# Output layer-norm of the graph layer: rows of `t` centred before the second product, variance by a ones matmul, gamma folded in across partitions

A Trainium2 kernel in raw Bass, reviewed for correctness before it was run.

## The reference

~~~python
import numpy as np
import jax
import jax.numpy as jnp
def _softmax(x, axis=-1):
    return jax.nn.softmax(x, axis=axis)
def _gelu(x):
    return jax.nn.gelu(x, approximate=True)
def _silu(x):
    return jax.nn.silu(x)
def _sigmoid(x):
    return jax.nn.sigmoid(x)
def _layernorm(x, axis=-1, eps=1e-05):
    m = jnp.mean(x, axis=axis, keepdims=True)
    v = jnp.var(x, axis=axis, keepdims=True)
    return (x - m) / jnp.sqrt(v + eps)
def _scatter_add(tgt, idx, src, axis=0):
    return tgt.at[idx].add(src)
def _segment_sum(src, seg, n):
    return jax.ops.segment_sum(src, seg, n)
kernel_name = 'mk_adj_preln_d1_adj_r2_351932'
def setup_inputs(seed: int=0):
    np.random.seed(seed)
    _w = jnp.asarray
    def _rec_inputs():
        import jax
        import jax.numpy as jnp
        _gk = jax.random.key(seed)
        x = 0.0001732 + 1 * jax.random.normal(jax.random.fold_in(_gk, 1), (5120, 64), jnp.float32)
        _w = (1.0 + jnp.arange(5120, dtype=jnp.float32)) ** (-0.5)
        _w = _w / _w.mean()
        _pij = jnp.clip(0.00078125 * _w[:, None] * _w[None, :], 0.0, 1.0)
        _a = jax.random.uniform(jax.random.fold_in(_gk, 2), (5120, 5120)) < _pij
        _af = _a.astype(jnp.float32)
        _af = _af * jax.random.uniform(jax.random.fold_in(_gk, 3), (5120, 5120), jnp.float32, 0.05, 0.02)
        adj = _af
        return (x, adj)
    x, adj = _rec_inputs()
    def _L0_gnn_setup():
        import jax, jax.numpy as jnp
        import numpy as np
        N_USERS = 2048
        N_ITEMS = 3072
        EMB = 64
        LN_EPS = 1e-05
        key = jax.random.key(seed)
        ks = jax.random.split(key, 10)
        N = N_USERS + N_ITEMS
        ego = jax.random.normal(ks[0], (N, EMB), jnp.float32)
        adj = (jax.random.uniform(ks[1], (N, N), jnp.float32) < 0.01).astype(jnp.float32) * 0.02
        xav = float(np.sqrt(6.0 / (EMB + EMB)))
        W_u = jax.random.uniform(ks[2], (EMB, EMB), jnp.float32, -xav, xav)
        W_i = jax.random.uniform(ks[3], (EMB, EMB), jnp.float32, -xav, xav)
        diag_u = jax.random.uniform(ks[4], (N_USERS,), jnp.float32, 0.99, 1.01)
        diag_i = jax.random.uniform(ks[5], (N_ITEMS,), jnp.float32, 0.99, 1.01)
        par_u = jax.random.uniform(ks[6], (2,), jnp.float32, 0.0, 0.99)
        par_i = jax.random.uniform(ks[7], (2,), jnp.float32, 0.0, 0.99)
        ln_gamma = jnp.ones((EMB,), jnp.float32)
        ln_beta = jnp.zeros((EMB,), jnp.float32)
        return {'ego_embeddings': ego, 'adj': adj, 'W_u': W_u, 'diag_u': diag_u, 'par_u': par_u, 'W_i': W_i, 'diag_i': diag_i, 'par_i': par_i, 'ln_gamma': ln_gamma, 'ln_beta': ln_beta}
    _L0_gnn_all = _L0_gnn_setup()
    _L0_gnn_in = {k: v for k, v in _L0_gnn_all.items() if k in ('W_u', 'diag_u', 'par_u', 'W_i', 'diag_i', 'par_i', 'ln_gamma', 'ln_beta')}
    del _L0_gnn_all
    return {'x': x, 'adj': adj, 'L0_gnn_W_u': _L0_gnn_in['W_u'], 'L0_gnn_diag_u': _L0_gnn_in['diag_u'], 'L0_gnn_par_u': _L0_gnn_in['par_u'], 'L0_gnn_W_i': _L0_gnn_in['W_i'], 'L0_gnn_diag_i': _L0_gnn_in['diag_i'], 'L0_gnn_par_i': _L0_gnn_in['par_i'], 'L0_gnn_ln_gamma': _L0_gnn_in['ln_gamma'], 'L0_gnn_ln_beta': _L0_gnn_in['ln_beta']}
def reference(x, adj, L0_gnn_W_u, L0_gnn_diag_u, L0_gnn_par_u, L0_gnn_W_i, L0_gnn_diag_i, L0_gnn_par_i, L0_gnn_ln_gamma, L0_gnn_ln_beta):
    import jax
    import jax.numpy as jnp
    def _L0_gnn_ref(ego_embeddings, adj, W_u, diag_u, par_u, W_i, diag_i, par_i, ln_gamma, ln_beta):
        import jax, jax.numpy as jnp
        import numpy as np
        N_USERS = 2048
        N_ITEMS = 3072
        EMB = 64
        LN_EPS = 1e-05
        nu = diag_u.shape[0]
        res = ego_embeddings
        ego_u = ego_embeddings[:nu]
        ego_i = ego_embeddings[nu:]
        u = par_u[0] * par_u[1] * (diag_u[:, None] * ego_u @ W_u) + ego_u
        i = par_i[0] * par_i[1] * (diag_i[:, None] * ego_i @ W_i) + ego_i
        e = jnp.concatenate([u, i], axis=0)
        h = adj @ (adj.T @ e)
        mu = jnp.mean(h, axis=-1, keepdims=True)
        var = jnp.var(h, axis=-1, keepdims=True)
        out = (h - mu) * jax.lax.rsqrt(var + LN_EPS) * ln_gamma + ln_beta + res
        return out
    h = jnp.maximum(_layernorm(x, axis=-1), 0.0)
    x = x + _L0_gnn_ref(h, adj, L0_gnn_W_u, L0_gnn_diag_u, L0_gnn_par_u, L0_gnn_W_i, L0_gnn_diag_i, L0_gnn_par_i, L0_gnn_ln_gamma, L0_gnn_ln_beta)
    return x
_drawn_inputs = setup_inputs
def setup_inputs(seed=0):
    import zlib
    import numpy as np
    out = dict(_drawn_inputs(seed))
    spreads = {'L0_gnn_ln_gamma': (1.0, 0.2), 'L0_gnn_ln_beta': (0.0, 0.1)}
    factors = {'L0_gnn_diag_u': 8.0, 'L0_gnn_W_i': 2.924, 'L0_gnn_diag_i': 8.0}
    for name, (base, spread) in spreads.items():
        noise = np.random.default_rng([zlib.crc32(name.encode()), seed]).standard_normal(out[name].shape)
        drawn = base * np.exp(spread * noise) if base else spread * noise
        out[name] = jnp.asarray(drawn.astype(out[name].dtype))
    for name, factor in factors.items():
        out[name] = (out[name] * factor).astype(out[name].dtype)
    return out
~~~

## The kernel before

This version passed the check below.

~~~python
import itertools
from contextlib import ExitStack
import concourse.bass as bass
from concourse import mybir
P = 128
N = 5120
D = 64
N_USERS = 2048
Q = 32
QUADRANTS = P // Q
ROWS = 1024
GROUPS = N // ROWS
GT = ROWS // P
HALF = GT // 2
WIDE = 256
PANELS = N // WIDE
LAST = PANELS - 1
BLOCKS = WIDE // P
STRIPS = WIDE // Q
TURNED = GROUPS - 1
LOADED = GROUPS - 1
TILES = N // P
USER_GROUPS = N_USERS // ROWS
BANK = 512
GAMMA = TILES + 4
SMALL = GAMMA + 2 * D + 2 * P
UNITS = ((0, 4), (4, 8), (8, 16), (16, 24), (24, 32), (32, 40))
LATER = len(UNITS)
WARM = 4
LN_EPS = 1e-5
F32 = mybir.dt.float32
ALU = mybir.AluOpType
ACT = mybir.ActivationFunctionType
AX = mybir.AxisListType
def gnn_layer(nc, x, small, adj_rows, adj_cols, out):
    ctx = ExitStack()
    with ctx:
        def sb(name, shape):
            return ctx.enter_context(nc.sbuf_tensor(name, shape, F32))
        def ps(name, shape):
            return ctx.enter_context(nc.psum_tensor(name, shape, F32))
        def sem(name):
            return ctx.enter_context(nc.semaphore(name))
        natural = sb("natural", [P, 2, GROUPS, GT, WIDE])
        strips = sb("strips", [P, 2, STRIPS, TURNED, GT, Q])
        cols = sb("cols", [P, 2, 2, BLOCKS, BANK])
        xs = sb("xs", [P, TILES, D])
        e = sb("e", [P, TILES, D])
        ident = sb("ident", [P, P])
        centre = sb("centre", [P, P])
        smalls = sb("smalls", [P, SMALL])
        diag_s = smalls[:, 0:TILES]
        par = smalls[:, TILES:TILES + 4].rearrange("p (n v) -> p n v", n=2)
        gamma_s = smalls[:, GAMMA:GAMMA + D]
        beta_s = smalls[:, GAMMA + D:GAMMA + 2 * D]
        wdiag = smalls[:, GAMMA + 2 * D:SMALL].rearrange("p (n c) -> p n c", n=2)
        eps = sb("eps", [P, 1])
        idle = sb("idle", [P, 1])
        centred = sb("centred", [P, HALF, GT, D])
        squares = sb("squares", [P, 2, GT, D])
        scaled = sb("scaled", [P, 2, GT, D])
        h_in = strips[:, 1].rearrange("p c m t i -> p (c m t i)")[:, 0:TILES * D].rearrange("p (t d) -> p t d", d=D)
        total = sb("total", [P, 2, GT])
        var = sb("var", [P, 2, GT])
        rstd = sb("rstd", [P, 2, GT])
        rstd_diag = sb("rstd_diag", [P, 2, GT])
        across = sb("across", [P, 2, BANK])
        h_across = natural[:, 0, 0].rearrange("p t c -> p (t c)").rearrange("p (m k q i) -> p m k q i", m=TURNED,
                                                                            k=HALF, q=QUADRANTS)
        t_high = sb("t_high", [D, WIDE])
        t_sum = sb("t_sum", [D, WIDE])
        t = centred.rearrange("p a (b u) d -> p a b u d", b=BLOCKS)
        h_acc = ps("h_acc", [P, GROUPS, BANK])
        t_acc = ps("t_acc", [P, 2, BANK])
        s_x = [sem(f"s_x{u}") for u in range(LATER)]
        s_small = sem("s_small")
        s_natural = [[sem(f"s_natural{a}{m}") for m in range(GROUPS)] for a in range(2)]
        s_cols = [sem(f"s_cols{a}") for a in range(2)]
        s_eps = sem("s_eps")
        s_idle = sem("s_idle")
        s_zero = sem("s_zero")
        s_ident = sem("s_ident")
        s_centre_part = sem("s_centre_part")
        s_centre = sem("s_centre")
        s_scale = sem("s_scale")
        s_total = sem("s_total")
        s_centred = sem("s_centred")
        s_squares = sem("s_squares")
        s_var = sem("s_var")
        s_std = sem("s_std")
        s_rstd = sem("s_rstd")
        s_rstd_diag = sem("s_rstd_diag")
        s_h = sem("s_h")
        s_turned = sem("s_turned")
        s_positive = sem("s_positive")
        s_dhw = sem("s_dhw")
        s_e_part = sem("s_e_part")
        s_e = sem("s_e")
        s_res_part = sem("s_res_part")
        s_res = sem("s_res")
        s_first = sem("s_first")
        s_strips = sem("s_strips")
        s_t_high = sem("s_t_high")
        s_t_sum = sem("s_t_sum")
        s_t_part = sem("s_t_part")
        s_t = sem("s_t")
        s_loaded_done = sem("s_loaded_done")
        s_strips_done = sem("s_strips_done")
        s_strips_last = sem("s_strips_last")
        s_o_low = sem("s_o_low")
        s_o_high = sem("s_o_high")
        s_o_loaded = sem("s_o_loaded")
        s_o_centred = sem("s_o_centred")
        s_o_gamma = sem("s_o_gamma")
        s_o_scaled = sem("s_o_scaled")
        s_o_added = sem("s_o_added")
        s_o_done = sem("s_o_done")
        s_out = sem("s_out")
        def middle_steps(eng, step):
            with eng.Fori(1, PANELS // 2 - 1) as i:
                step(2 * i, 0, i)
                step(2 * i + 1, 1, i)
            step(LAST - 1, 0, LAST // 2)
        def firsts(g, m):
            return GROUPS * g + m + 1
        def firsts_0(g, m):
            if g == 0:
                return (1, 3, 5, 6, 7)[m]
            return (2, 4, 8, 9, 10)[m]
        def out_bank(m):
            return (t_acc[:, 0], t_acc[:, 1], h_acc[:, 0], h_acc[:, 1], h_acc[:, 2])[m]
        def strips_across(half, q):
            return (h_across[:, 2 * half:2 * half + 2, :, q:q + 2].rearrange("p m k q i -> p q (m k) i"),
                    h_acc[:, q:q + 2, 2 * P * half:2 * P * (half + 1)].rearrange("p q (k i) -> p q k i", i=Q))
        def rows_of(m):
            return slice(GT * m, GT * (m + 1))
        def unit(u):
            return slice(*UNITS[u])
        def of(buffer, u):
            lo, hi = UNITS[u]
            return buffer[:, u % 2, 0:hi - lo]
        def unit_bank(u):
            lo, hi = UNITS[u]
            return h_acc[:, u % GROUPS, 0:(hi - lo) * D]
        def centred_of(u):
            lo, hi = UNITS[u]
            at = lo // GT % HALF
            return centred[:, at, lo % GT:lo % GT + hi - lo]
        def by_tile(v):
            return v.unsqueeze(2).to_broadcast([P, v.shape[1], D])
        block = ctx.enter_context(nc.Block())
        @block.sync
        def _(sp):
            def load_x(u):
                sp.dma_start(xs[:, unit(u), :], x[:, unit(u), :]).then_inc(s_x[u], 16)
            def load_natural(g, m):
                sp.dma_start(natural[:, g % 2, m].rearrange("p t c -> p (t c)"),
                             adj_rows[g, m]).then_inc(s_natural[g % 2][m], 16)
            def load_cols(g):
                sp.dma_start(cols[:, g % 2].rearrange("p s b c -> p (s b c)"),
                             adj_cols[g]).then_inc(s_cols[g % 2], 16)
            load_x(0)
            sp.dma_start(smalls[:], small).then_inc(s_small, 16)
            load_natural(0, 0)
            load_x(3)
            load_natural(1, 0)
            load_x(4)
            load_x(5)
            for m in (1, 2):
                for g in range(2):
                    load_natural(g, m)
            for g in range(2):
                for m in (3, 4):
                    load_natural(g, m)
            load_cols(0)
            for g in range(2, PANELS):
                for m in range(GROUPS):
                    sp.wait_ge(s_first, firsts_0(g - 2, m) if g < 4 else firsts(g - 2, m))
                    if m < TURNED:
                        sp.wait_ge(s_strips, TURNED * (g - 2) + m + 1)
                    load_natural(g, m)
                if g == 2:
                    load_cols(1)
                sp.wait_ge(s_loaded_done, g - 1)
                load_cols(g)
            for m in range(GROUPS):
                if m < LOADED:
                    sp.wait_ge(s_o_added, m + 1)
                else:
                    sp.wait_ge(s_o_done, 1)
                sp.dma_start(out[:, rows_of(m), :], xs[:, rows_of(m), :]).then_inc(s_out, 16)
            sp.wait_ge(s_out, 16 * GROUPS)
        @block.gpsimd
        def _(pool):
            nc.gpsimd.memset(eps[:], LN_EPS).then_inc(s_eps, 1)
            nc.gpsimd.memset(scaled[:, 0], 0.0).then_inc(s_idle, 1)
            nc.gpsimd.memset(ident[:], 0.0).then_inc(s_zero, 1)
            pool.wait_ge(s_zero, 1)
            nc.gpsimd.affine_select(out=ident[:], in_=ident[:], compare_op=ALU.not_equal, fill=1.0, base=0,
                                    pattern=[[-1, P]], channel_multiplier=1).then_inc(s_ident, 1)
            nc.gpsimd.memset(centre[:], 0.0).then_inc(s_zero, 1)
            pool.wait_ge(s_small, 16)
            for n, (lo, hi) in enumerate(((0, N_USERS // P), (N_USERS // P, TILES))):
                nc.gpsimd.tensor_scalar(diag_s[:, lo:hi], diag_s[:, lo:hi], par[:, n, 0:1], par[:, n, 1:2],
                                        ALU.mult, ALU.mult).then_inc(s_scale, 1)
            for m in range(GROUPS):
                pool.wait_ge(s_e, LATER)
                nc.gpsimd.tensor_tensor(xs[:, rows_of(m), :], xs[:, rows_of(m), :], h_in[:, rows_of(m), :],
                                        ALU.add).then_inc(s_res_part, 1)
            for m in range(GROUPS):
                pool.wait_ge(s_res_part, m + 1)
                nc.gpsimd.tensor_tensor(xs[:, rows_of(m), :], xs[:, rows_of(m), :],
                                        beta_s.unsqueeze(1).to_broadcast([P, GT, D]),
                                        ALU.add).then_inc(s_res, 1)
            pool.wait_ge(s_zero, 2)
            pool.wait_ge(s_res, GROUPS)
            for d in range(2):
                half = slice(D * d, D * (d + 1))
                nc.gpsimd.memset(centre[half, half], -1.0 / D).then_inc(s_centre_part, 1)
            pool.wait_ge(s_centre_part, 2)
            nc.gpsimd.affine_select(out=centre[:], in_=centre[:], compare_op=ALU.not_equal, fill=1.0 - 1.0 / D,
                                    base=0, pattern=[[-1, P]], channel_multiplier=1).then_inc(s_centre, 1)
            for m in range(LOADED):
                pool.wait_ge(s_o_scaled, m + 1)
                nc.gpsimd.tensor_tensor(xs[:, rows_of(m), :], scaled[:, m % 2], xs[:, rows_of(m), :],
                                        ALU.add).then_inc(s_o_added, 1)
        @block.scalar
        def _(act):
            for u in (1, 2):
                act.dma_start(xs[:, unit(u), :], x[:, unit(u), :]).then_inc(s_x[u], 16)
            act.wait_ge(s_eps, 1)
            nc.scalar.activation(idle[:], eps[:], ACT.Sqrt)
            def square(u):
                act.wait_ge(s_centred, u + 1)
                if u >= 2:
                    act.wait_ge(s_var, u - 1)
                nc.scalar.activation(of(squares, u), centred_of(u), ACT.Square).then_inc(s_squares, 1)
            def std(n, tiles=GT):
                act.wait_ge(s_var, n + 1)
                nc.scalar.activation(var[:, n % 2, 0:tiles], var[:, n % 2, 0:tiles], ACT.Sqrt, bias=eps[:],
                                     scale=1.0 / D).then_inc(s_std, 1)
            def positive(u):
                act.wait_ge(s_turned, u + 1)
                if u >= 2:
                    act.wait_ge(s_dhw, u - 1)
                lo, hi = UNITS[u]
                nc.scalar.activation(across[:, u % 2, 0:(hi - lo) * D], unit_bank(u),
                                     ACT.Relu).then_inc(s_positive, 1)
            def layer_input(u):
                act.wait_ge(s_rstd, u + 1)
                for n, k in enumerate(range(*UNITS[u])):
                    last = nc.scalar.activation(h_in[:, k], centred_of(u)[:, n], ACT.Relu,
                                                scale=rstd[:, u % 2, n:n + 1])
                last.then_inc(s_h, 1)
            def keep_t_high(g, a, done):
                act.wait_ge(s_first, done)
                if not (isinstance(g, int) and g == 0):
                    act.wait_ge(s_t_sum, g)
                nc.scalar.copy(t_high[:], t_acc[D:2 * D, a, 0:WIDE]).then_inc(s_t_high, 1)
            def spread_t(g, a):
                act.wait_ge(s_t_part, g + 1)
                for q in range(1, QUADRANTS):
                    part = t[Q * q:Q * (q + 1), a]
                    nc.scalar.copy(part[:, :, 0:QUADRANTS - q], t[0:Q, a, :, q:QUADRANTS])
                    last = nc.scalar.copy(part[:, :, QUADRANTS - q:QUADRANTS], t[0:Q, a, :, 0:q])
                last.then_inc(s_t, 1)
            def step(g, a, half):
                keep_t_high(g, a, firsts(g, GROUPS - 1))
                spread_t(g, a)
            square(0)
            positive(0)
            std(0, 4)
            square(1)
            layer_input(0)
            positive(1)
            std(1, 4)
            square(2)
            positive(2)
            layer_input(1)
            square(3)
            std(2)
            std(3)
            positive(3)
            square(4)
            layer_input(2)
            positive(4)
            std(4)
            layer_input(3)
            square(5)
            positive(5)
            std(5)
            layer_input(4)
            layer_input(5)
            for g in range(2):
                keep_t_high(g, g, firsts_0(g, GROUPS - 1))
                spread_t(g, g)
            middle_steps(act, step)
            step(LAST, LAST % 2, LAST // 2)
            def square_out(m):
                n = LATER + m
                act.wait_ge(s_o_centred, m + 1)
                act.wait_ge(s_var, n - 1)
                nc.scalar.activation(squares[:, n % 2], out_bank(m).rearrange("p (k d) -> p k d", d=D),
                                     ACT.Square).then_inc(s_squares, 1)
                std(n)
            act.wait_ge(s_strips_last, 1)
            for half in range(2):
                nc.scalar.copy(*strips_across(half, 0)).then_inc(s_o_low, 1)
            square_out(0)
            square_out(1)
            act.wait_ge(s_loaded_done, PANELS)
            nc.scalar.copy(across[:, 0], h_acc[:, LOADED]).then_inc(s_o_loaded, 1)
            for m in range(2, GROUPS):
                square_out(m)
        @block.vector
        def _(dve):
            def row_sums(u):
                dve.wait_ge(s_x[u], 16)
                nc.vector.tensor_reduce(of(total, u), xs[:, unit(u), :], AX.X, ALU.add).then_inc(s_total, 1)
            def centre_rows(u):
                dve.wait_ge(s_total, u + 1)
                if u == LATER - 1:
                    dve.wait_ge(s_h, 2)
                nc.vector.scalar_tensor_tensor(centred_of(u), by_tile(of(total, u)), -1.0 / D, xs[:, unit(u), :],
                                               ALU.mult, ALU.add).then_inc(s_centred, 1)
            def sum_squares(n, tiles=GT):
                dve.wait_ge(s_squares, n + 1)
                nc.vector.tensor_reduce(var[:, n % 2, 0:tiles], squares[:, n % 2, 0:tiles], AX.X,
                                        ALU.add).then_inc(s_var, 1)
            def inverse_deviation(n, tiles=GT):
                dve.wait_ge(s_std, n + 1)
                if 2 <= n < LATER:
                    dve.wait_ge(s_h, n - 1)
                nc.vector.reciprocal(rstd[:, n % 2, 0:tiles], var[:, n % 2, 0:tiles]).then_inc(s_rstd, 1)
                dve.wait_ge(s_rstd, n + 1)
                return by_tile(rstd[:, n % 2, 0:tiles])
            def scale_by_diag(u):
                if u == 0:
                    dve.wait_ge(s_scale, 2)
                nc.vector.tensor_tensor(of(rstd_diag, u), of(rstd, u), diag_s[:, unit(u)],
                                        ALU.mult).then_inc(s_rstd_diag, 1)
            def embed_part(u):
                dve.wait_ge(s_rstd_diag, u + 1)
                dve.wait_ge(s_dhw, u + 1)
                nc.vector.tensor_tensor(e[:, unit(u), :], unit_bank(u).rearrange("p (k d) -> p k d", d=D),
                                        by_tile(of(rstd_diag, u)), ALU.mult).then_inc(s_e_part, 1)
            def embed(u):
                dve.wait_ge(s_e_part, u + 1)
                dve.wait_ge(s_h, u + 1)
                nc.vector.tensor_tensor(e[:, unit(u), :], e[:, unit(u), :], h_in[:, unit(u), :],
                                        ALU.add).then_inc(s_e, 1)
            def turn_strips(g, a, half, m):
                dve.wait_ge(s_natural[a][m], 16 * (half + 1))
                if isinstance(g, int) and g == 1 and m == 0:
                    dve.wait_ge(s_res_part, GROUPS)
                if not (isinstance(g, int) and g < 2):
                    dve.wait_ge(s_strips_done, g - 1)
                nc.vector.transpose(strips[:, a, :, m].rearrange("p c t i -> p t c i"),
                                    natural[:, a, m].rearrange("p t (c j) -> p t c j", j=Q)).then_inc(s_strips, 1)
            def keep_t(g, a):
                dve.wait_ge(s_t_high, g + 1)
                if not (isinstance(g, int) and g == 0):
                    dve.wait_ge(s_t_part, g)
                nc.vector.tensor_tensor(t_sum[:], t_acc[0:D, a, 0:WIDE], t_high[:], ALU.add).then_inc(s_t_sum, 1)
                dve.wait_ge(s_t_sum, g + 1)
                for d in range(D // Q):
                    last = nc.vector.transpose(t[0:Q, a, :, :, Q * d:Q * (d + 1)],
                                               t_sum[Q * d:Q * (d + 1), :].rearrange("p (b u j) -> p b u j", b=BLOCKS,
                                                                                     j=Q))
                last.then_inc(s_t_part, 1)
            def step(g, a, half):
                for m in range(TURNED):
                    turn_strips(g, a, half, m)
                keep_t(g, a)
            def deviation(u):
                inverse_deviation(u, UNITS[u][1] - UNITS[u][0])
            row_sums(0)
            centre_rows(0)
            row_sums(1)
            sum_squares(0, 4)
            centre_rows(1)
            deviation(0)
            row_sums(2)
            sum_squares(1, 4)
            scale_by_diag(0)
            centre_rows(2)
            embed_part(0)
            deviation(1)
            embed(0)
            row_sums(3)
            centre_rows(3)
            scale_by_diag(1)
            sum_squares(2)
            sum_squares(3)
            embed_part(1)
            embed(1)
            row_sums(4)
            centre_rows(4)
            deviation(2)
            scale_by_diag(2)
            deviation(3)
            embed_part(2)
            row_sums(5)
            sum_squares(4)
            embed(2)
            scale_by_diag(3)
            centre_rows(5)
            deviation(4)
            embed_part(3)
            scale_by_diag(4)
            embed(3)
            sum_squares(5)
            turn_strips(0, 0, 0, 0)
            deviation(5)
            embed_part(4)
            scale_by_diag(5)
            embed(4)
            embed_part(5)
            embed(5)
            turn_strips(0, 0, 0, 1)
            keep_t(0, 0)
            turn_strips(0, 0, 0, 2)
            turn_strips(0, 0, 0, 3)
            for m in range(TURNED):
                turn_strips(1, 1, 0, m)
            keep_t(1, 1)
            middle_steps(dve, step)
            step(LAST, LAST % 2, LAST // 2)
            dve.wait_ge(s_strips_last, 1)
            for half in range(2):
                nc.vector.tensor_copy(*strips_across(half, 2)).then_inc(s_o_high, 1)
            gamma_rows = gamma_s.unsqueeze(1).to_broadcast([P, GT, D])
            for m in range(GROUPS):
                sum_squares(LATER + m)
                if m >= 2:
                    dve.wait_ge(s_o_added, m - 1)
                nc.vector.tensor_tensor(scaled[:, m % 2], out_bank(m).rearrange("p (k d) -> p k d", d=D),
                                        gamma_rows, ALU.mult).then_inc(s_o_gamma, 1)
                r = inverse_deviation(LATER + m)
                dve.wait_ge(s_o_gamma, m + 1)
                nc.vector.tensor_tensor(scaled[:, m % 2], scaled[:, m % 2], r, ALU.mult).then_inc(s_o_scaled, 1)
            dve.wait_ge(s_o_scaled, GROUPS)
            dve.wait_ge(s_res, GROUPS)
            nc.vector.tensor_tensor(xs[:, rows_of(LOADED), :], scaled[:, LOADED % 2], xs[:, rows_of(LOADED), :],
                                    ALU.add).then_inc(s_o_done, 1)
        @block.tensor
        def _(pe):
            def warm(rounds):
                for _ in range(rounds):
                    for s in range(2):
                        nc.tensor.matmul(t_acc[D * s:D * (s + 1), 1, 0:WIDE], scaled[:, 0, 0, :],
                                         scaled[:, 0, 0:HALF, :], start=True, stop=True)
            def turn_unit(u):
                if u == 0:
                    pe.wait_ge(s_ident, 1)
                pe.wait_ge(s_centred, u + 1)
                if u >= GROUPS:
                    pe.wait_ge(s_e_part, u - GROUPS + 1)
                lo, hi = UNITS[u]
                for b in range((hi - lo) // 2):
                    last = nc.tensor.transpose(unit_bank(u)[:, P * b:P * (b + 1)],
                                               centred_of(u)[:, 2 * b:2 * b + 2, :].rearrange("p k d -> p (k d)"),
                                               ident[:])
                last.then_inc(s_turned, 1)
            def weights(u):
                if u == 0:
                    pe.wait_ge(s_small, 16)
                pe.wait_ge(s_positive, u + 1)
                lo, hi = UNITS[u]
                for b in range((hi - lo) // 2):
                    last = nc.tensor.matmul(unit_bank(u)[:, P * b:P * (b + 1)], across[:, u % 2, P * b:P * (b + 1)],
                                            wdiag[:, int(lo >= N_USERS // P)], start=True, stop=True)
                last.then_inc(s_dhw, 1)
            def first(g, a, half, m, ks=range(HALF)):
                if ks[0] == 0:
                    pe.wait_ge(s_natural[a][m], 16 * (half + 1))
                if m == 0 and not (isinstance(g, int) and g < 2):
                    pe.wait_ge(s_t_sum, g - 1)
                for k in ks:
                    for s in range(2):
                        last = nc.tensor.matmul(t_acc[D * s:D * (s + 1), a, 0:WIDE], e[:, GT * m + 2 * k + s, :],
                                                natural[:, a, m, HALF * s + k],
                                                start=(m == 0 and k == 0),
                                                stop=(m == GROUPS - 1 and k == HALF - 1))
                if ks[-1] == HALF - 1:
                    last.then_inc(s_first, 1)
            def second_loaded(g, a, half):
                pe.wait_ge(s_cols[a], 16 * (half + 1))
                pe.wait_ge(s_t, g + 1)
                for b in range(BLOCKS):
                    for s in range(2):
                        last = nc.tensor.matmul(h_acc[D * s:D * (s + 1), LOADED], t[:, a, b, 0, :], cols[:, a, s, b],
                                                start=(isinstance(g, int) and g == 0 and b == 0),
                                                stop=(isinstance(g, int) and g == LAST and b == BLOCKS - 1),
                                                skip_group_check=True)
                last.then_inc(s_loaded_done, 1)
            def second_strips(g, a):
                pe.wait_ge(s_strips, TURNED * (g + 1))
                pe.wait_ge(s_t, g + 1)
                for b, u in itertools.product(range(BLOCKS), range(QUADRANTS)):
                    for q in range(QUADRANTS):
                        part = slice(Q * q, Q * (q + 1))
                        c = QUADRANTS * b + (q + u) % QUADRANTS
                        for s in range(2):
                            rows = strips[part, a, c, :, HALF * s:HALF * (s + 1)].rearrange("p m k i -> p m (k i)")
                            last = nc.tensor.matmul(h_acc[D * s:D * (s + 1), q],
                                                    t[part, a, b, u, :], rows,
                                                    start=(isinstance(g, int) and g == 0 and b == 0 and u == 0),
                                                    stop=(isinstance(g, int) and g == LAST and b == BLOCKS - 1
                                                          and u == QUADRANTS - 1),
                                                    skip_group_check=True)
                return last
            def step(g, a, half):
                for m in range(GROUPS):
                    first(g, a, half, m)
                second_loaded(g - 1, 1 - a, half - 1 + a)
                second_strips(g - 1, 1 - a).then_inc(s_strips_done, 1)
            def out_turn(m):
                if m == 0:
                    pe.wait_ge(s_centre, 1)
                    pe.wait_ge(s_t_sum, PANELS)
                if m == LOADED:
                    pe.wait_ge(s_o_loaded, 1)
                else:
                    half = 0 if m < 2 else 1
                    pe.wait_ge(s_o_low, half + 1)
                    pe.wait_ge(s_o_high, half + 1)
                for k in range(HALF):
                    part = across[:, 0, P * k:P * (k + 1)] if m == LOADED else h_across[:, m, k].rearrange(
                        "p q i -> p (q i)")
                    last = nc.tensor.matmul(out_bank(m)[:, P * k:P * (k + 1)], part, centre[:], start=True, stop=True)
                last.then_inc(s_o_centred, 1)
            pe.wait_ge(s_idle, 1)
            warm(WARM)
            turn_unit(0)
            turn_unit(1)
            weights(0)
            turn_unit(2)
            weights(1)
            weights(2)
            pe.wait_ge(s_e, 1)
            first(0, 0, 0, 0, range(2))
            turn_unit(3)
            first(1, 1, 0, 0, range(2))
            turn_unit(4)
            weights(3)
            pe.wait_ge(s_e, 2)
            first(0, 0, 0, 0, range(2, HALF))
            first(1, 1, 0, 0, range(2, HALF))
            pe.wait_ge(s_e, 3)
            first(0, 0, 0, 1)
            turn_unit(5)
            first(1, 1, 0, 1)
            weights(4)
            weights(5)
            for m in (2, 3, 4):
                pe.wait_ge(s_e, m + 2)
                first(0, 0, 0, m)
            for m in (2, 3, 4):
                first(1, 1, 0, m)
            second_loaded(0, 0, 0)
            second_strips(0, 0).then_inc(s_strips_done, 1)
            middle_steps(pe, step)
            for m in range(GROUPS):
                first(LAST, LAST % 2, LAST // 2, m)
            second_strips(LAST - 1, 0).then_inc(s_strips_done, 1)
            second_strips(LAST, 1).then_inc(s_strips_last, 1)
            second_loaded(LAST - 1, 0, LAST // 2)
            out_turn(0)
            out_turn(1)
            second_loaded(LAST, 1, LAST // 2)
            for m in range(2, GROUPS):
                out_turn(m)
def kernel(x, adj, L0_gnn_W_u, L0_gnn_diag_u, L0_gnn_par_u, L0_gnn_W_i, L0_gnn_diag_i, L0_gnn_par_i,
           L0_gnn_ln_gamma, L0_gnn_ln_beta):
    import concourse.bacc as bacc
    import numpy as np
    from concourse.bass_utils import run_bass_kernel_spmd
    def tiles(v):
        v = np.asarray(v)
        v = np.moveaxis(v.reshape(GROUPS, 2, HALF, P, *v.shape[1:]), (3, 0, 2, 1), (0, 1, 2, 3))
        return np.ascontiguousarray(v).reshape(P, TILES, *v.shape[4:])
    by_rows = np.asarray(adj).reshape(GROUPS, GT, P, PANELS, WIDE)
    by_cols = np.asarray(adj)[ROWS * LOADED:].reshape(2, BANK, PANELS, BLOCKS, P)
    small = np.zeros((P, SMALL), np.float32)
    small[:, 0:TILES] = tiles(np.concatenate([np.asarray(L0_gnn_diag_u), np.asarray(L0_gnn_diag_i)]))
    for n, (w, v) in enumerate(((L0_gnn_W_u, L0_gnn_par_u), (L0_gnn_W_i, L0_gnn_par_i))):
        small[:, TILES + 2 * n:TILES + 2 * (n + 1)] = np.asarray(v)
        for d in range(2):
            at = GAMMA + 2 * D + P * n + D * d
            small[D * d:D * (d + 1), at:at + D] = np.asarray(w)
    small[:, GAMMA:GAMMA + D] = np.asarray(L0_gnn_ln_gamma)
    small[:, GAMMA + D:GAMMA + 2 * D] = np.asarray(L0_gnn_ln_beta)
    arrays = {
        "x": tiles(x),
        "small": small,
        "adj_rows": np.ascontiguousarray(by_rows.transpose(3, 0, 2, 1, 4)).reshape(PANELS, GROUPS, P, GT * WIDE),
        "adj_cols": np.ascontiguousarray(by_cols.transpose(2, 4, 0, 3, 1)).reshape(PANELS, P, 2 * BLOCKS * BANK),
    }
    nc = bacc.Bacc("TRN2", target_bir_lowering=False, num_devices=1)
    ins = [nc.dram_tensor(name, a.shape, F32, kind="ExternalInput").ap() for name, a in arrays.items()]
    out = nc.dram_tensor("out", (P, TILES, D), F32, kind="ExternalOutput").ap()
    gnn_layer(nc, *ins, out)
    got = run_bass_kernel_spmd(nc, [arrays], core_ids=[0]).results[0]["out"]
    got = np.moveaxis(np.asarray(got).reshape(P, GROUPS, HALF, 2, D), (1, 3, 2, 0), (0, 1, 2, 3))
    return np.ascontiguousarray(got).reshape(N, D)
~~~

## The change

Because `h = adj @ t` is linear, subtracting each `t` row's mean over the 64 features makes `h` arrive already centred, so the centring matmul at the end becomes a plain transpose. The scalar engine squares the accumulated `h` straight out of PSUM, and a matmul with a two-column block of ones sums the squares per row. Meanwhile the vector engine multiplies `h` by gamma as a per-partition scalar. One multiply by the inverse deviation and one residual add then finish each row group, which shortens the tail of the kernel.

~~~diff
--- before.py
+++ after.py
@@ -22,9 +22,9 @@
 TILES = N // P
 USER_GROUPS = N_USERS // ROWS
 BANK = 512
 GAMMA = TILES + 4
-SMALL = GAMMA + 2 * D + 2 * P
+SMALL = GAMMA + 1 + D + 2 * P
 UNITS = ((0, 4), (4, 8), (8, 16), (16, 24), (24, 32), (32, 40))
 LATER = len(UNITS)
 WARM = 4
 LN_EPS = 1e-5
@@ -46,15 +46,15 @@
         cols = sb("cols", [P, 2, 2, BLOCKS, BANK])
         xs = sb("xs", [P, TILES, D])
         e = sb("e", [P, TILES, D])
         ident = sb("ident", [P, P])
-        centre = sb("centre", [P, P])
+        ones = sb("ones", [P, 2])
         smalls = sb("smalls", [P, SMALL])
         diag_s = smalls[:, 0:TILES]
         par = smalls[:, TILES:TILES + 4].rearrange("p (n v) -> p n v", n=2)
-        gamma_s = smalls[:, GAMMA:GAMMA + D]
-        beta_s = smalls[:, GAMMA + D:GAMMA + 2 * D]
-        wdiag = smalls[:, GAMMA + 2 * D:SMALL].rearrange("p (n c) -> p n c", n=2)
+        gamma_s = smalls[:, GAMMA:GAMMA + 1]
+        beta_s = smalls[:, GAMMA + 1:GAMMA + 1 + D]
+        wdiag = smalls[:, GAMMA + 1 + D:SMALL].rearrange("p (n c) -> p n c", n=2)
         eps = sb("eps", [P, 1])
         idle = sb("idle", [P, 1])
         centred = sb("centred", [P, HALF, GT, D])
         squares = sb("squares", [P, 2, GT, D])
@@ -66,23 +66,29 @@
         rstd_diag = sb("rstd_diag", [P, 2, GT])
         across = sb("across", [P, 2, BANK])
         h_across = natural[:, 0, 0].rearrange("p t c -> p (t c)").rearrange("p (m k q i) -> p m k q i", m=TURNED,
                                                                             k=HALF, q=QUADRANTS)
+        h_squares = natural[:, 0, 1].rearrange("p t c -> p (t c)").rearrange("p (m k q i) -> p m k q i", m=TURNED,
+                                                                              k=HALF, q=QUADRANTS)
+        out_std = sb("out_std", [P, TILES])
+        out_rstd = sb("out_rstd", [P, TILES])
+        t_total = sb("t_total", [Q, STRIPS])
         t_high = sb("t_high", [D, WIDE])
         t_sum = sb("t_sum", [D, WIDE])
         t = centred.rearrange("p a (b u) d -> p a b u d", b=BLOCKS)
         h_acc = ps("h_acc", [P, GROUPS, BANK])
         t_acc = ps("t_acc", [P, 2, BANK])
+        v_acc = ps("v_acc", [P, BANK])
         s_x = [sem(f"s_x{u}") for u in range(LATER)]
         s_small = sem("s_small")
         s_natural = [[sem(f"s_natural{a}{m}") for m in range(GROUPS)] for a in range(2)]
         s_cols = [sem(f"s_cols{a}") for a in range(2)]
         s_eps = sem("s_eps")
         s_idle = sem("s_idle")
         s_zero = sem("s_zero")
         s_ident = sem("s_ident")
-        s_centre_part = sem("s_centre_part")
-        s_centre = sem("s_centre")
+        s_ones_zero = sem("s_ones_zero")
+        s_ones = sem("s_ones")
         s_scale = sem("s_scale")
         s_total = sem("s_total")
         s_centred = sem("s_centred")
         s_squares = sem("s_squares")
@@ -101,18 +107,21 @@
         s_first = sem("s_first")
         s_strips = sem("s_strips")
         s_t_high = sem("s_t_high")
         s_t_sum = sem("s_t_sum")
+        s_t_turned = sem("s_t_turned")
+        s_t_total = sem("s_t_total")
         s_t_part = sem("s_t_part")
         s_t = sem("s_t")
         s_loaded_done = sem("s_loaded_done")
         s_strips_done = sem("s_strips_done")
         s_strips_last = sem("s_strips_last")
-        s_o_low = sem("s_o_low")
-        s_o_high = sem("s_o_high")
-        s_o_loaded = sem("s_o_loaded")
-        s_o_centred = sem("s_o_centred")
-        s_o_gamma = sem("s_o_gamma")
+        s_o_copied = sem("s_o_copied")
+        s_o_squares = sem("s_o_squares")
+        s_o_var = sem("s_o_var")
+        s_o_std = sem("s_o_std")
+        s_o_rstd = sem("s_o_rstd")
+        s_o_turned = sem("s_o_turned")
         s_o_scaled = sem("s_o_scaled")
         s_o_added = sem("s_o_added")
         s_o_done = sem("s_o_done")
         s_out = sem("s_out")
@@ -128,10 +137,14 @@
                 return (1, 3, 5, 6, 7)[m]
             return (2, 4, 8, 9, 10)[m]
         def out_bank(m):
             return (t_acc[:, 0], t_acc[:, 1], h_acc[:, 0], h_acc[:, 1], h_acc[:, 2])[m]
-        def strips_across(half, q):
-            return (h_across[:, 2 * half:2 * half + 2, :, q:q + 2].rearrange("p m k q i -> p q (m k) i"),
+        def out_vars(m):
+            return (v_acc, h_acc[:, 3], v_acc)[m // 2][:, 0:(2 * GT if m < LOADED else GT)]
+        def tiles_of(m):
+            return slice(GT * m, GT * min(m + 2, GROUPS))
+        def strips_across(to, half, q):
+            return (to[:, 2 * half:2 * half + 2, :, q:q + 2].rearrange("p m k q i -> p q (m k) i"),
                     h_acc[:, q:q + 2, 2 * P * half:2 * P * (half + 1)].rearrange("p q (k i) -> p q k i", i=Q))
         def rows_of(m):
             return slice(GT * m, GT * (m + 1))
         def unit(u):
@@ -182,13 +195,13 @@
                 if g == 2:
                     load_cols(1)
                 sp.wait_ge(s_loaded_done, g - 1)
                 load_cols(g)
-            for m in range(GROUPS):
-                if m < LOADED:
+            for m in (0, 1, 2, 4):
+                if m < 2:
                     sp.wait_ge(s_o_added, m + 1)
                 else:
-                    sp.wait_ge(s_o_done, 1)
+                    sp.wait_ge(s_o_done, m // 2)
                 sp.dma_start(out[:, rows_of(m), :], xs[:, rows_of(m), :]).then_inc(s_out, 16)
             sp.wait_ge(s_out, 16 * GROUPS)
         @block.gpsimd
         def _(pool):
@@ -197,9 +210,9 @@
             nc.gpsimd.memset(ident[:], 0.0).then_inc(s_zero, 1)
             pool.wait_ge(s_zero, 1)
             nc.gpsimd.affine_select(out=ident[:], in_=ident[:], compare_op=ALU.not_equal, fill=1.0, base=0,
                                     pattern=[[-1, P]], channel_multiplier=1).then_inc(s_ident, 1)
-            nc.gpsimd.memset(centre[:], 0.0).then_inc(s_zero, 1)
+            nc.gpsimd.memset(ones[:], 0.0).then_inc(s_ones_zero, 1)
             pool.wait_ge(s_small, 16)
             for n, (lo, hi) in enumerate(((0, N_USERS // P), (N_USERS // P, TILES))):
                 nc.gpsimd.tensor_scalar(diag_s[:, lo:hi], diag_s[:, lo:hi], par[:, n, 0:1], par[:, n, 1:2],
                                         ALU.mult, ALU.mult).then_inc(s_scale, 1)
@@ -211,17 +224,13 @@
                 pool.wait_ge(s_res_part, m + 1)
                 nc.gpsimd.tensor_tensor(xs[:, rows_of(m), :], xs[:, rows_of(m), :],
                                         beta_s.unsqueeze(1).to_broadcast([P, GT, D]),
                                         ALU.add).then_inc(s_res, 1)
-            pool.wait_ge(s_zero, 2)
+            pool.wait_ge(s_ones_zero, 1)
             pool.wait_ge(s_res, GROUPS)
             for d in range(2):
-                half = slice(D * d, D * (d + 1))
-                nc.gpsimd.memset(centre[half, half], -1.0 / D).then_inc(s_centre_part, 1)
-            pool.wait_ge(s_centre_part, 2)
-            nc.gpsimd.affine_select(out=centre[:], in_=centre[:], compare_op=ALU.not_equal, fill=1.0 - 1.0 / D,
-                                    base=0, pattern=[[-1, P]], channel_multiplier=1).then_inc(s_centre, 1)
-            for m in range(LOADED):
+                nc.gpsimd.memset(ones[D * d:D * (d + 1), d:d + 1], 1.0).then_inc(s_ones, 1)
+            for n, m in enumerate((0, 1, 3)):
                 pool.wait_ge(s_o_scaled, m + 1)
                 nc.gpsimd.tensor_tensor(xs[:, rows_of(m), :], scaled[:, m % 2], xs[:, rows_of(m), :],
                                         ALU.add).then_inc(s_o_added, 1)
         @block.scalar
@@ -295,24 +304,23 @@
                 keep_t_high(g, g, firsts_0(g, GROUPS - 1))
                 spread_t(g, g)
             middle_steps(act, step)
             step(LAST, LAST % 2, LAST // 2)
-            def square_out(m):
-                n = LATER + m
-                act.wait_ge(s_o_centred, m + 1)
-                act.wait_ge(s_var, n - 1)
-                nc.scalar.activation(squares[:, n % 2], out_bank(m).rearrange("p (k d) -> p k d", d=D),
-                                     ACT.Square).then_inc(s_squares, 1)
-                std(n)
+            def out_deviation(m):
+                act.wait_ge(s_o_var, m // 2 + 1)
+                nc.scalar.activation(out_std[:, tiles_of(m)], out_vars(m), ACT.Sqrt, bias=eps[:],
+                                     scale=1.0 / D).then_inc(s_o_std, 1)
             act.wait_ge(s_strips_last, 1)
             for half in range(2):
-                nc.scalar.copy(*strips_across(half, 0)).then_inc(s_o_low, 1)
-            square_out(0)
-            square_out(1)
+                for q in (2, 0):
+                    nc.scalar.activation(*strips_across(h_squares, half, q), ACT.Square).then_inc(s_o_squares, 1)
+            out_deviation(0)
             act.wait_ge(s_loaded_done, PANELS)
-            nc.scalar.copy(across[:, 0], h_acc[:, LOADED]).then_inc(s_o_loaded, 1)
-            for m in range(2, GROUPS):
-                square_out(m)
+            nc.scalar.activation(across[:, 1], h_acc[:, LOADED], ACT.Square).then_inc(s_o_squares, 1)
+            out_deviation(2)
+            out_deviation(4)
+            act.wait_ge(s_o_added, 3)
+            act.dma_start(out[:, rows_of(3), :], xs[:, rows_of(3), :]).then_inc(s_out, 16)
         @block.vector
         def _(dve):
             def row_sums(u):
                 dve.wait_ge(s_x[u], 16)
@@ -366,9 +374,15 @@
                 for d in range(D // Q):
                     last = nc.vector.transpose(t[0:Q, a, :, :, Q * d:Q * (d + 1)],
                                                t_sum[Q * d:Q * (d + 1), :].rearrange("p (b u j) -> p b u j", b=BLOCKS,
                                                                                      j=Q))
-                last.then_inc(s_t_part, 1)
+                last.then_inc(s_t_turned, 1)
+                rows = t[0:Q, a].rearrange("p b u d -> p (b u) d")
+                dve.wait_ge(s_t_turned, g + 1)
+                nc.vector.tensor_reduce(t_total[:], rows, AX.X, ALU.add).then_inc(s_t_total, 1)
+                dve.wait_ge(s_t_total, g + 1)
+                nc.vector.scalar_tensor_tensor(rows, t_total[:].unsqueeze(2).to_broadcast([Q, STRIPS, D]), -1.0 / D,
+                                               rows, ALU.mult, ALU.add).then_inc(s_t_part, 1)
             def step(g, a, half):
                 for m in range(TURNED):
                     turn_strips(g, a, half, m)
                 keep_t(g, a)
@@ -425,25 +439,40 @@
                 turn_strips(1, 1, 0, m)
             keep_t(1, 1)
             middle_steps(dve, step)
             step(LAST, LAST % 2, LAST // 2)
+            def out_scale(m):
+                if m % 2 == 0:
+                    dve.wait_ge(s_o_std, m // 2 + 1)
+                    nc.vector.reciprocal(out_rstd[:, tiles_of(m)], out_std[:, tiles_of(m)]).then_inc(s_o_rstd, 1)
+                    dve.wait_ge(s_o_rstd, m // 2 + 1)
+                dve.wait_ge(s_o_turned, m + 1)
+                if m in (2, 3):
+                    dve.wait_ge(s_o_added, m - 1)
+                if m == LOADED:
+                    dve.wait_ge(s_o_done, 1)
+                nc.vector.tensor_tensor(scaled[:, m % 2], out_bank(m).rearrange("p (k d) -> p k d", d=D),
+                                        by_tile(out_rstd[:, rows_of(m)]), ALU.mult).then_inc(s_o_scaled, 1)
+            def out_add(m):
+                dve.wait_ge(s_o_scaled, m + 1)
+                nc.vector.tensor_tensor(xs[:, rows_of(m), :], scaled[:, m % 2], xs[:, rows_of(m), :],
+                                        ALU.add).then_inc(s_o_done, 1)
             dve.wait_ge(s_strips_last, 1)
+            dve.wait_ge(s_small, 16)
             for half in range(2):
-                nc.vector.tensor_copy(*strips_across(half, 2)).then_inc(s_o_high, 1)
-            gamma_rows = gamma_s.unsqueeze(1).to_broadcast([P, GT, D])
-            for m in range(GROUPS):
-                sum_squares(LATER + m)
-                if m >= 2:
-                    dve.wait_ge(s_o_added, m - 1)
-                nc.vector.tensor_tensor(scaled[:, m % 2], out_bank(m).rearrange("p (k d) -> p k d", d=D),
-                                        gamma_rows, ALU.mult).then_inc(s_o_gamma, 1)
-                r = inverse_deviation(LATER + m)
-                dve.wait_ge(s_o_gamma, m + 1)
-                nc.vector.tensor_tensor(scaled[:, m % 2], scaled[:, m % 2], r, ALU.mult).then_inc(s_o_scaled, 1)
-            dve.wait_ge(s_o_scaled, GROUPS)
+                for q in (0, 2):
+                    nc.vector.tensor_scalar(*strips_across(h_across, half, q), gamma_s, None,
+                                            ALU.mult).then_inc(s_o_copied, 1)
+            out_scale(0)
+            out_scale(1)
+            dve.wait_ge(s_loaded_done, PANELS)
+            nc.vector.tensor_scalar(across[:, 0], h_acc[:, LOADED], gamma_s, None, ALU.mult).then_inc(s_o_copied, 1)
+            out_scale(2)
             dve.wait_ge(s_res, GROUPS)
-            nc.vector.tensor_tensor(xs[:, rows_of(LOADED), :], scaled[:, LOADED % 2], xs[:, rows_of(LOADED), :],
-                                    ALU.add).then_inc(s_o_done, 1)
+            out_add(2)
+            out_scale(3)
+            out_scale(4)
+            out_add(4)
         @block.tensor
         def _(pe):
             def warm(rounds):
                 for _ in range(rounds):
@@ -514,23 +543,38 @@
                 for m in range(GROUPS):
                     first(g, a, half, m)
                 second_loaded(g - 1, 1 - a, half - 1 + a)
                 second_strips(g - 1, 1 - a).then_inc(s_strips_done, 1)
+            def across_of(buffer, spare, m, k):
+                if m == LOADED:
+                    return across[:, spare, P * k:P * (k + 1)]
+                return buffer[:, m, k].rearrange("p q i -> p (q i)")
+            def out_var(m):
+                if m == 0:
+                    pe.wait_ge(s_ones, 2)
+                    pe.wait_ge(s_o_squares, 2)
+                elif m == 2:
+                    pe.wait_ge(s_o_squares, 4)
+                    pe.wait_ge(s_o_copied, 4)
+                else:
+                    pe.wait_ge(s_o_squares, 5)
+                    pe.wait_ge(s_o_std, 1)
+                for j in range(m, min(m + 2, GROUPS)):
+                    for k in range(HALF):
+                        at = GT * (j - m) + 2 * k
+                        last = nc.tensor.matmul(out_vars(m)[:, at:at + 2], across_of(h_squares, 1, j, k), ones[:],
+                                                start=True, stop=True)
+                last.then_inc(s_o_var, 1)
             def out_turn(m):
                 if m == 0:
-                    pe.wait_ge(s_centre, 1)
                     pe.wait_ge(s_t_sum, PANELS)
+                    pe.wait_ge(s_o_copied, 2)
                 if m == LOADED:
-                    pe.wait_ge(s_o_loaded, 1)
-                else:
-                    half = 0 if m < 2 else 1
-                    pe.wait_ge(s_o_low, half + 1)
-                    pe.wait_ge(s_o_high, half + 1)
+                    pe.wait_ge(s_o_copied, 5)
                 for k in range(HALF):
-                    part = across[:, 0, P * k:P * (k + 1)] if m == LOADED else h_across[:, m, k].rearrange(
-                        "p q i -> p (q i)")
-                    last = nc.tensor.matmul(out_bank(m)[:, P * k:P * (k + 1)], part, centre[:], start=True, stop=True)
-                last.then_inc(s_o_centred, 1)
+                    last = nc.tensor.transpose(out_bank(m)[:, P * k:P * (k + 1)], across_of(h_across, 0, m, k),
+                                               ident[:])
+                last.then_inc(s_o_turned, 1)
             pe.wait_ge(s_idle, 1)
             warm(WARM)
             turn_unit(0)
             turn_unit(1)
@@ -565,13 +609,17 @@
                 first(LAST, LAST % 2, LAST // 2, m)
             second_strips(LAST - 1, 0).then_inc(s_strips_done, 1)
             second_strips(LAST, 1).then_inc(s_strips_last, 1)
             second_loaded(LAST - 1, 0, LAST // 2)
+            out_var(0)
             out_turn(0)
             out_turn(1)
             second_loaded(LAST, 1, LAST // 2)
-            for m in range(2, GROUPS):
-                out_turn(m)
+            out_var(2)
+            out_turn(2)
+            out_turn(3)
+            out_var(4)
+            out_turn(4)
 def kernel(x, adj, L0_gnn_W_u, L0_gnn_diag_u, L0_gnn_par_u, L0_gnn_W_i, L0_gnn_diag_i, L0_gnn_par_i,
            L0_gnn_ln_gamma, L0_gnn_ln_beta):
     import concourse.bacc as bacc
     import numpy as np
@@ -586,12 +634,12 @@
     small[:, 0:TILES] = tiles(np.concatenate([np.asarray(L0_gnn_diag_u), np.asarray(L0_gnn_diag_i)]))
     for n, (w, v) in enumerate(((L0_gnn_W_u, L0_gnn_par_u), (L0_gnn_W_i, L0_gnn_par_i))):
         small[:, TILES + 2 * n:TILES + 2 * (n + 1)] = np.asarray(v)
         for d in range(2):
-            at = GAMMA + 2 * D + P * n + D * d
+            at = GAMMA + 1 + D + P * n + D * d
             small[D * d:D * (d + 1), at:at + D] = np.asarray(w)
-    small[:, GAMMA:GAMMA + D] = np.asarray(L0_gnn_ln_gamma)
-    small[:, GAMMA + D:GAMMA + 2 * D] = np.asarray(L0_gnn_ln_beta)
+    small[:, GAMMA] = np.tile(np.asarray(L0_gnn_ln_gamma), 2)
+    small[:, GAMMA + 1:GAMMA + 1 + D] = np.asarray(L0_gnn_ln_beta)
     arrays = {
         "x": tiles(x),
         "small": small,
         "adj_rows": np.ascontiguousarray(by_rows.transpose(3, 0, 2, 1, 4)).reshape(PANELS, GROUPS, P, GT * WIDE),
~~~

## The check

The check is the build for the chip, then a run in the instruction-level simulator with its race detector on. The run must end, and the outputs must be finite and agree with the reference within bounds. The ways it can end:

A. it passes
B. a data race: two accesses to the same memory (SBUF, PSUM or DRAM) that nothing orders, a PSUM bank conflict among them
C. a semaphore race: a wait that different increments can meet, or an increment or clear that is not ordered with a wait and can change what the wait sees
D. deadlock or hang: instructions wait on each other for ever, whether the build finds the cycle, the simulator stops, or the run times out
E. NaN or inf turns up in an output or on the way
F. wrong values: finite, but they differ from the reference by more than the check allows
G. a read of memory that was never written or still holds another tile's data, or an access out of bounds
H. the build refuses the kernel: no space, an operand or instruction that the hardware rules do not allow, or a check of the builder such as low-precision accumulation
I. the chip stops the program with an error

## The review, before the run

**Algebra and layout.** Centring `t` over D centres `h`. `h_acc` has partition `D*s+d`, so `np.tile(gamma, 2)` is the right per-partition scalar. `ones[D*d:D*(d+1), d:d+1]` gives column `s` at `at = GT*(j-m)+2*k`, which matches tile order `8m+2k+s`. The new `smalls` offsets agree on both sides: gamma 44, beta 45, `wdiag` 109, end 365.

**Centring chain in `keep_t`.** The transposes raise `s_t_turned`, the reduce waits `g + 1`, and the in-place update waits `s_t_total`. `s_t_part` now follows the update, so `spread_t` copies centred rows. Reuse of `t_total` and `t_sum` is held by `dve.wait_ge(s_t_part, g)`. Reuse of `t` is still held by `s_strips_done`. Each new semaphore gets one increment per panel, 20 in all. Safe.

**Space.** PSUM is 5 + 2 + 1 = 8 banks exactly. SBUF is about 209.4 KB per partition, below the previous version. `h_squares` reuses `natural[:, 0, 1]`, last needed for panel 18. `s_strips_last` follows both the PE reads and, through `s_strips`, the DVE reads.

**Tail counts.**
- `s_o_squares`: 2 means half 0, 4 both halves, 5 the loaded group. `s_o_copied` counts the same way.
- `s_o_var` and `s_o_std` reach 3, and `s_o_turned` and `s_o_scaled` reach 5.
- `s_o_added` reaches 3 (groups 0, 1, 3) and `s_o_done` reaches 2 (groups 2, 4).
- `s_out` gets four increments from sync and one from scalar, 80 against `16 * GROUPS`.

No cycle: PE passes `out_turn(1)` on `s_o_copied` 2, then `second_loaded(LAST)` releases both other engines.

**Reuse of buffers.** `scaled[:, 0]` is held by `s_o_added` 1, then `s_o_done` 1. `scaled[:, 1]` is held by `s_o_added` 2. The second use of `v_acc` waits `s_o_std` 1. PE writes to `h_acc` banks 3, 0, 1 and 2 follow four squares and four copies. `t_acc` waits `s_t_sum` 20. Every PE write against a read is ordered.

**Reads of one bank by two engines: least trusted.** Previously ACT evacuated banks 0 and 1 while DVE evacuated banks 2 and 3, and `s_squares` separated the later reads of each output bank. Now both engines read all of `h_acc`.

ACT runs `for q in (2, 0)` and DVE `for q in (0, 2)`, both released by `s_strips_last`. The opposite order avoids a shared bank only while the engines stay in step, and no semaphore keeps them in step. Each instruction covers 512 elements. By the Trainium skill's VectorE cost table that is about (172+512)/1.2 = 570 ns on ACT and (120+512)/0.96 = 658 ns on DVE. ACT therefore reaches banks 0 and 1 while DVE is still reading them.

Bank 4 is plainer. Both engines issue `wait_ge(s_loaded_done, PANELS)`. ACT then squares `h_acc[:, LOADED]` into `across[:, 1]` while DVE multiplies the same bank into `across[:, 0]`. All partitions are the same and nothing lies between the two reads.

The skill's page "PSUM — Partial Sum Buffer" says ScalarE and VectorE reading one bank and quadrant together is a collision, reads against reads included. An ordinary race check needs one write, and there is none here. The outcome turns on whether the detector's PSUM bank rule covers two reads. No line of the kernel orders them.

**Other checks.** `tensor_scalar` with a `[P, 1]` pointer and `None` is an ordinary form, and its access patterns match the old copies. The `v_acc` columns read are all written. `eps` keeps the square root positive. Early centring should not hurt precision.

A 0.39, B 0.53, C 0.01, D 0.01, E 0.01, F 0.02, G 0.01, H 0.02, I 0.00

Forecast: B

## The result

The version failed with a data race.

~~~text
PsumBankConflict: PSUM bank conflict (core 0): DVE READ(h_acc) and the earlier Activation READ(h_acc) both use PSUM bank 0, partitions 0-31, and nothing orders them: the earlier instruction is Activation instruction #205 and engine DVE is only synchronized with Activation instructions through #201. Two engines may not access one 2048-byte PSUM bank within the same 32-partition quadrant at the same time, reads included and whether or not their bytes overlap (here partitions 0-127 on Activation and 0-127 on DVE): the bank is one single-ported RAM per partition and the hardware does not arbitrate. On trn2 the NEFF runs to completion and NRT reports TRAINIUM_NC_ERROR_TYPE_PSUM_COLLISION (NRT_EXEC_COMPLETED_WITH_ERR, code 1004), a colliding read can return corrupted data and a colliding Activation or DVE write is mostly dropped; measured for every pairing of a PE write, an Activation read or write and a DVE read or write in one block, clean across quadrants and across banks. Order the two with a semaphore wait, or put them on different banks. (neuron-cc's scheduler fences such pairs, in a pass concourse does not run; Tile serializes the accesses to each PSUM bank.)
Prior Instruction I-589 : ACT Activation out=[dt.float32@natural_set+3072:[[20480, 128], [32, 2], [128, 8], [1, 32]]] in=[dt.float32@h_acc_set+256:[[2560, 128], [512, 2], [1, 256]], 0, 1, 0] func=ActivationFunctionType.Square  update:S[s_o_squares]++1
Current Instruction I-849 : DVE TensorScalarPtr wait:S[s_small]>=16 out=[dt.float32@natural_set:[[20480, 128], [32, 2], [128, 8], [1, 32]]] in=[dt.float32@h_acc_set:[[2560, 128], [512, 2], [1, 256]], dt.float32@smalls_set+44:[[365, 128], [1, 1]]] op0=AluOpType.mult reverse0=False op1=AluOpType.bypass reverse1=False apply_transpose=False is_tensor_scalar_addr=False is_scalar_tensor_tensor=False is_tensor_tensor_scan=False negate_second_output=False  update:S[s_o_copied]++1
~~~

## The repair

A later version passed the same check. Against the failing version:

~~~diff
--- before.py
+++ after.py
@@ -310,9 +310,10 @@
                 nc.scalar.activation(out_std[:, tiles_of(m)], out_vars(m), ACT.Sqrt, bias=eps[:],
                                      scale=1.0 / D).then_inc(s_o_std, 1)
             act.wait_ge(s_strips_last, 1)
-            for half in range(2):
-                for q in (2, 0):
-                    nc.scalar.activation(*strips_across(h_squares, half, q), ACT.Square).then_inc(s_o_squares, 1)
+            for n, (half, q) in enumerate(((0, 2), (0, 0), (1, 0), (1, 2))):
+                if n % 2:
+                    act.wait_ge(s_o_copied, n)
+                nc.scalar.activation(*strips_across(h_squares, half, q), ACT.Square).then_inc(s_o_squares, 1)
             out_deviation(0)
             act.wait_ge(s_loaded_done, PANELS)
             nc.scalar.activation(across[:, 1], h_acc[:, LOADED], ACT.Square).then_inc(s_o_squares, 1)
@@ -458,13 +459,14 @@
                                         ALU.add).then_inc(s_o_done, 1)
             dve.wait_ge(s_strips_last, 1)
             dve.wait_ge(s_small, 16)
-            for half in range(2):
-                for q in (0, 2):
-                    nc.vector.tensor_scalar(*strips_across(h_across, half, q), gamma_s, None,
-                                            ALU.mult).then_inc(s_o_copied, 1)
+            for n, (half, q) in enumerate(((0, 0), (0, 2), (1, 2), (1, 0))):
+                if n % 2:
+                    dve.wait_ge(s_o_squares, n)
+                nc.vector.tensor_scalar(*strips_across(h_across, half, q), gamma_s, None,
+                                        ALU.mult).then_inc(s_o_copied, 1)
             out_scale(0)
             out_scale(1)
-            dve.wait_ge(s_loaded_done, PANELS)
+            dve.wait_ge(s_o_squares, 5)
             nc.vector.tensor_scalar(across[:, 0], h_acc[:, LOADED], gamma_s, None, ALU.mult).then_inc(s_o_copied, 1)
             out_scale(2)
             dve.wait_ge(s_res, GROUPS)
~~~

## Which parts matter

Each of these was run through the same check:

- only the part of the repair at lines 313 to 315 (from `for half in range(2):`) of the failing version: failed with a data race, as before
- only the part of the repair at lines 461 to 467 (from `for half in range(2):`) of the failing version: failed with a data race, as before

## Why

**The fault.** After `s_strips_last`, both engines read every bank of `h_acc`, and no semaphore orders the scalar engine's squares against the vector engine's multiplies by gamma on any bank they share. The scalar engine runs `for q in (2, 0):` inside `for half in range(2):`, with `ACT.Square`. The vector engine runs `for q in (0, 2):` over the same halves, multiplying by `gamma_s`. The reversed order means the two engines start on different banks. It does not order any later pair.

The version before had no such pair: the scalar engine copied banks 0 and 1 and alone copied `h_acc[:, LOADED]`, and the vector engine copied banks 2 and 3. The output banks that both engines read later were ordered by `s_squares`.

**The message.** The operands identify both instructions.

- The scalar instruction reads `h_acc_set+256`, so half is 1 (`2 * P * half` = 256) and q is 0. Its output is `natural_set+3072`: 2048 for `natural[:, 0, 1]` plus 2 × 512 for half 1. In the order (0,2), (0,0), (1,2), (1,0) that is the fourth square.
- The vector instruction reads `h_acc_set` and writes `natural_set`, both at offset 0. That is half 0, q 0, its first multiply.

Both read banks 0 and 1 on 128 partitions, in different columns. The rule goes by bank and quadrant, so different columns do not help. The vector engine is synchronized through scalar instruction #201 and the conflict is with #205. The gap of four fits the four squares, none of which the vector engine has waited for. "Earlier" is the checker's order; the pair need not overlap in time.

**What removes it.** Number the squares A1 to A5 and the multiplies D1 to D5; the fifth of each is on bank 4. The repaired order is A: (0,2), (0,0), (1,0), (1,2), and D: (0,0), (0,2), (1,2), (1,0).

- Banks 0 and 1: D1, then `act.wait_ge(s_o_copied, n)` with n = 1, then A2 and A3, then `dve.wait_ge(s_o_squares, n)` with n = 3, then D4.
- Banks 2 and 3: A1, then squares at 1, then D2 and D3, then copied at 3, then A4.
- Bank 4: `dve.wait_ge(s_o_squares, 5)` puts D5 behind A5. A5 itself waits for `s_loaded_done`, so D5 loses nothing when its own wait is replaced.

Every pair that shares a bank now has an order, so this cures the race and does not merely silence the check. The swap in half 1 orders nothing alone. It lets each engine stay on one bank pair for two instructions, so two waits per side are enough. Half 0 still comes first on both engines, so `out_var` and `out_turn` keep their counts of 2 and 4. A1 and D1 wait on none of the other engine's reads, A2 waits on D1, D2 on A1, A4 on D3 and D4 on A3, so the exchange has no cycle.

**What the part runs show.** Each side alone still failed with a data race. The code agrees:

- With only the scalar part, D2 and A1 share banks 2 and 3 with no order, and bank 4 stays open.
- With only the vector part, D1 and A2 share banks 0 and 1 with no order. Bank 4 is already ordered in that version, so the bank 4 wait alone does not suffice.

The messages of those two runs are not shown.

**What has nothing to do with it.** The centring of `t`, the `ones` matmul, `v_acc`, the gamma layout, the plain transposes and the split stores are unchanged by the repair, and the repaired version passed. `dve.wait_ge(s_small, 16)` appears in the message only because it sits on the instruction.

**Not settled.** The check stopped at bank 0, so whether it would have reported bank 4 by itself is not run. Whether the reads overlap in time is not shown either.

## On a chip

It can do harm: the Trainium skill's page "PSUM — Partial Sum Buffer" records that ScalarE and VectorE reads overlapping on one bank and quadrant raise `PSUM_COLLISION` (status 1004) and mostly return wrong data. The tool message names the same error and says that a colliding read can return corrupted data. Whether these particular reads meet in time was not run on a chip; the code leaves that to the engines' relative timing.

## The review in hindsight

The review was right. The deciding step was to list the readers of each bank of `h_acc` before and after the change, and to see that the opposite q order "avoids a shared bank only while the engines stay in step, and no semaphore keeps them in step". It also weighed a checker that wants at least one write against a bank rule that counts reads, and chose the bank rule.

One step is weaker than it sounds: "ACT therefore reaches banks 0 and 1 while DVE is still reading them." That treats an instruction over two banks as one access. The pattern `[512, 2], [1, 256]` reads 256 columns of the first bank and then 256 of the second. By the review's own figures, DVE would already be in bank 1 when ACT starts on bank 0 at 570 ns. The estimate shows overlapping instructions, not a shared bank at one moment. The conclusion did not need it, because the missing order is enough for the check.

The review called bank 4 "plainer", while the tool stopped at bank 0. Both pairs lack an order in the code, so this changes nothing in the forecast.

## What to carry to other kernels

When a change makes a second engine read a PSUM tensor, list the readers as well as the writers of each bank and quadrant, and find the semaphore that orders every pair on different engines. Two reads count, even of different columns. Visiting the banks in opposite order on two engines is not an order; each hand-over needs a wait, and here the waits on one side alone still failed.
